# Sheaf message passing and four graph convolutions over one edge list

A Trainium2 kernel in raw Bass, and a series of changes to it. Each change is traced through the code, then its result is given.

The edges are cut into `NB` bodies of 1024, held as 8 columns of 128, and the Vector engine computes for each body the range of 128-node windows that its `dst` values span. A histogram of node degrees is summed in `bank[0]` from one-hot matmuls, then the sheaf pass runs: Pool gathers source rows, PE, ACT and Vector build two messages per edge, one summed by window in `agg` and one scattered with accumulate into four DRAM accumulators `acc_src`. Four further passes gather table rows, sum them by window with one-hot matmuls in `bank[0]`, and apply the dense layers between passes. Every engine has its own stream, and hand-written semaphore counts order them: `sum_done` and `sum_copied` for `bank[7]` and `sums`, `gathered` and `ix_ready` for the two halves of `g`, and `scattered` for each accumulator.

## The inputs

The reference program's inputs, by name, type and shape:

~~~text
x: float32 [12500, 16]
src: int32 [400000]
dst: int32 [400000]
edge_weight: float32 [400000]
L0_gnn_W1: float32 [64, 32]
L0_gnn_b1: float32 [64]
L0_gnn_W2: float32 [16, 64]
L0_gnn_b2: float32 [16]
L1_gnn_w0: float32 [16, 128]
L1_gnn_b0: float32 [128]
L1_gnn_w1: float32 [128, 128]
L1_gnn_b1: float32 [128]
L1_gnn_w2: float32 [128, 128]
L1_gnn_b2: float32 [128]
L1_gnn_w3: float32 [128, 16]
L1_gnn_b3: float32 [16]
~~~

## The kernel

This version passes the check below.

~~~python
from contextlib import ExitStack
import numpy as np
import concourse.bass as bass
from concourse import mybir
F32 = mybir.dt.float32
I32 = mybir.dt.int32
I16 = mybir.dt.int16
BF16 = mybir.dt.bfloat16
ALU = mybir.AluOpType
ACT = mybir.ActivationFunctionType
AX = mybir.AxisListType
P = 128
U = 8
BE = U * P
Q = 4
NREG = 3
def build(nc, x, src, dst, edge_weight, W1, b1, W2, b2, w0, c0, w1, c1, w2, c2, w3, c3, out):
    N, D = x.shape
    E = src.shape[0]
    H0 = W1.shape[0]
    HID = w1.shape[0]
    NW = -(-N // P)
    NP = NW * P
    PADN = NP - 1
    LASTN = N - (NW - 1) * P
    NT = -(-E // (2 * BE)) * 2 * U
    NB = NT // U
    CH = -(-(NT + 2 * U) // P)
    CT = CH * P
    FT = E // P
    FC = FT // P
    LASTT = FT - FC * P
    NBR = CT // U
    DT = 2 * D
    assert E % P == 0 and FC == CH - 1 and D == 16 and 2 * H0 == P and HID == P and LASTN < P
    with ExitStack() as ctx:
        def sb(name, shape, dt=F32):
            return ctx.enter_context(nc.sbuf_tensor(name, shape, dt))
        def sem(name):
            return ctx.enter_context(nc.semaphore(name))
        def dram(name, shape, dt=F32):
            return nc.dram_tensor(name, shape, dt, kind="Internal").ap()
        src_flat = dram("src_flat", (CT * P,))
        dst_flat = dram("dst_flat", (CT * P,))
        rng_dram = dram("rng_dram", (2, NBR))
        tab_sheaf = dram("tab_sheaf", (NP, DT))
        tab_gcn = [dram("tab_gcn0", (NP, D)), dram("tab_gcn1", (NP, HID)),
                   dram("tab_gcn2", (NP, HID)), dram("tab_gcn3", (NP, D))]
        acc_src = [dram(f"acc_src{q}", (NP + P, D)) for q in range(Q)]
        iota = sb("iota", [P, NP], I16)
        nodeid = sb("nodeid", [P, NW])
        ident = sb("ident", [P, P])
        later = sb("later", [P, P])
        trash = sb("trash", [P, 1])
        srcT = sb("srcT", [P, CT])
        dstT = sb("dstT", [P, CT])
        whT = sb("whT", [P, CT])
        srcI = sb("srcI", [P, CT], I32)
        big = sb("big", [P, NP])
        agg = sb("agg", [P, NW, D + 1])
        xin = sb("xin", [P, NW, D])
        y = sb("y", [P, NW, D])
        hn = sb("hn", [P, NW, DT])
        g = sb("g", [P, 2, U, HID])
        oh = sb("oh", [P, U, P])
        ix = sb("ix", [P, 2, U], I32)
        six = sb("six", [P, 2, U], I32)
        sums = sb("sums", [P, 2, U, D])
        rng = sb("rng", [1, NBR, NREG], I32)
        rrow = sb("rrow", [1, 2, NBR])
        rint = sb("rint", [1, 2, NBR], I32)
        rcnt = sb("rcnt", [1, 3, NBR])
        bmm = sb("bmm", [P, 2, 4])
        w1T = sb("w1T", [2 * D, P])
        w2T = sb("w2T", [P, 2 * D])
        wn1 = sb("wn1", [P, 2 * D])
        wn2 = sb("wn2", [D, P])
        b1c = sb("b1c", [P, 1])
        b2r = sb("b2r", [P, 2 * D])
        wg = [sb("wg0", [D, HID]), sb("wg1", [HID, HID]), sb("wg2", [HID, HID]), sb("wg3", [HID, D])]
        cg = [sb(f"cg{k}", [HID, 1]) for k in range(3)]
        c3r = sb("c3r", [P, D])
        xt = sb("xt", [P, U, 2 * D + 1])
        st = sb("st", [P, 4, NW])
        dinv = sb("dinv", [P, NW])
        dinv2 = sb("dinv2", [P, NW])
        sm = sb("sm", [P, 8, U, 2])
        dots = sb("dots", [P, U, 7])
        nat = [big[:, a * CT:(a + 1) * CT] for a in range(3)]
        bodies = big[0:NBR // 4, 0:4 * BE]
        NTH = NT // 2
        digit = [big[:, a * NTH:(a + 1) * NTH].bitcast(BF16) for a in range(4)]
        digit_i = [big[:, 4 * NTH + a * NT:4 * NTH + (a + 1) * NT].bitcast(I32) for a in range(2)]
        hist = [g[:, a].rearrange("p u f -> p (u f)").bitcast(BF16)[:, 0:U * (P + NW)] for a in range(2)]
        off = [0]
        def carve(n):
            off[0] += n
            return big[:, off[0] - n:off[0]]
        drow = [carve(BE) for _ in range(2)]
        srow = [carve(BE) for _ in range(2)]
        ohT = carve(BE)
        eq = carve(BE)
        eqm = carve(BE)
        hid = carve(BE)
        xT = carve(BE)
        prod = carve(U * 7 * D)
        uv = carve(U * 2 * D)
        q1 = carve(U * 2 * D)
        q2 = carve(U * 2 * D)
        msg_d = carve(U * (D + 1)).rearrange("p (u f) -> p u f", f=D + 1)
        msg_s = carve(U * D).rearrange("p (u f) -> p u f", f=D)
        assert off[0] <= NP
        sc = [big[:, k * NW * D:(k + 1) * NW * D].rearrange("p (w f) -> p w f", f=D) for k in range(Q)]
        wide = big[:].rearrange("p (w f) -> p w f", f=HID)
        NU = 7 if NW % 7 == 0 else 2
        z = sb("z", [P, NU, HID])
        zT = sb("zT", [P, NU, P])
        zR = sb("zR", [P, NU, P])
        assert NW % NU == 0
        bank = [ctx.enter_context(nc.psum_tensor(f"bank{k}", [P, 512], F32)) for k in range(8)]
        pT = [bank[1], bank[2]]
        pH = [bank[3], bank[4]]
        consts_dma = sem("consts_dma")
        x_in = sem("x_in")
        iota_done = sem("iota_done")
        pads_set = sem("pads_set")
        nat_in = sem("nat_in")
        nat_f = sem("nat_f")
        flat_out = sem("flat_out")
        turned = sem("turned")
        turned_out = sem("turned_out")
        bodies_in = sem("bodies_in")
        mm_done = sem("mm_done")
        mm_out = sem("mm_out")
        mm_in = sem("mm_in")
        rng_done = sem("rng_done")
        hist_oh = [sem("hist_oh0"), sem("hist_oh1")]
        hist_mm = [sem("hist_mm0"), sem("hist_mm1")]
        hist_end = sem("hist_end")
        wt_in = sem("wt_in")
        wt_turned = sem("wt_turned")
        zeroed = sem("zeroed")
        acc_zero = sem("acc_zero")
        need_root = sem("need_root")
        root_done = sem("root_done")
        tab_ready = [sem(f"tab_ready{p}") for p in range(5)]
        tab_out = [sem(f"tab_out{p}") for p in range(5)]
        ix_ready = [sem(f"ix_ready{p}") for p in range(5)]
        gathered = [[sem(f"gathered{p}_{h}") for h in range(2)] for p in range(5)]
        oh_ready = [sem(f"oh_ready{p}") for p in range(5)]
        agg_done = [sem(f"agg_done{p}") for p in range(5)]
        row_in = [sem("row_in0"), sem("row_in1")]
        ohT_ready = sem("ohT_ready")
        xd_done = sem("xd_done")
        rows_done = sem("rows_done")
        xt_ready = sem("xt_ready")
        xT_done = sem("xT_done")
        xT_copied = sem("xT_copied")
        hid_done = sem("hid_done")
        hid_copied = sem("hid_copied")
        uv_done = sem("uv_done")
        msg_ready = sem("msg_ready")
        sum_done = sem("sum_done")
        sum_copied = sem("sum_copied")
        pool_steps = sem("pool_steps")
        pe_steps = sem("pe_steps")
        dve_steps = sem("dve_steps")
        scattered = [sem(f"scattered{q}") for q in range(Q)]
        acc_in = sem("acc_in")
        z_ready = [sem(f"z_ready{k}") for k in range(3)]
        zT_done = [sem(f"zT_done{k}") for k in range(3)]
        zT_copied = [sem(f"zT_copied{k}") for k in range(3)]
        zH_done = [sem(f"zH_done{k}") for k in range(3)]
        zR_copied = [sem(f"zR_copied{k}") for k in range(3)]
        zW_done = [sem(f"zW_done{k}") for k in range(3)]
        y_ready = sem("y_ready")
        stored = sem("stored")
        GF = [DT, D, HID, HID, D]
        AF = [D + 1, D, HID, HID, D]
        tables = [tab_sheaf] + tab_gcn
        def rows(t, f):
            return t.rearrange("(w p) f -> p w f", p=P)
        def turn_groups():
            for a in range(3):
                for c in range(0, CH, 4):
                    yield a, c, min(4, CH - c)
        def gview(p, h):
            flat = g[:, h].rearrange("p u f -> p (u f)")
            return flat[:, 0:U * GF[p]].rearrange("p (u f) -> p u f", f=GF[p])
        def window_sums(p):
            return wide if AF[p] == HID else agg[:, :, 0:AF[p]]
        def visits(eng, b):
            first = eng.value_load(rng[0:1, bass.ds(b, 1), 0:1], min_val=0, max_val=NB * NW - 1)
            end = eng.value_load(rng[0:1, bass.ds(b, 1), 1:2], min_val=1, max_val=NB * NW)
            shift = eng.value_load(rng[0:1, bass.ds(b, 1), 2:3], min_val=-NB * NW, max_val=NW - 1)
            return first, end, shift
        def window(w):
            return nc.s_assert_within(w, 0, NW - 1, skip_runtime_bounds_check_because=(
                "a body's visits go from the window of its least dst to that of its greatest"))
        def roots(act, k):
            v = (st[:, 1, :], st[:, 2, :], st[:, 2, :], st[:, 1, :])[k]
            act.wait_ge(need_root, k + 1)
            act.activation(v, v, ACT.Sqrt).then_inc(root_done, 1)
        block = ctx.enter_context(nc.Block())
        @block.sync
        def _(sp):
            sp.wait_ge(pads_set, 1)
            for a, t in enumerate((src, dst, edge_weight)):
                to = nat[a] if a == 2 else nat[a].bitcast(I32)
                to = to.rearrange("t (c p) -> t c p", p=P)
                sp.dma_start(to[:, 0:FC, :], t[0:FC * P * P].rearrange("(c t p) -> t c p", c=FC, p=P)).then_inc(nat_in, 16)
                sp.dma_start(to[0:LASTT, FC, :], t[FC * P * P:E].rearrange("(t p) -> t p", p=P)).then_inc(nat_in, 16)
            sp.dma_start(xin[:, 0:NW - 1, :], rows(x[0:(NW - 1) * P], D)).then_inc(x_in, 16)
            sp.dma_start(xin[0:LASTN, NW - 1, :], x[(NW - 1) * P:N]).then_inc(x_in, 16)
            sp.dma_start(wn1[0:H0, 0:2 * D], W1).then_inc(wt_in, 16)
            sp.dma_start(wn1[H0:P, 0:D], W1[:, D:2 * D]).then_inc(wt_in, 16)
            sp.dma_start(wn1[H0:P, D:2 * D], W1[:, 0:D]).then_inc(wt_in, 16)
            sp.dma_start(wn2[:, 0:H0], W2).then_inc(wt_in, 16)
            sp.dma_start(wn2[:, H0:P], W2).then_inc(wt_in, 16)
            sp.dma_start(b1c[0:H0, :], b1.rearrange("(h o) -> h o", o=1)).then_inc(consts_dma, 16)
            sp.dma_start(b1c[H0:P, :], b1.rearrange("(h o) -> h o", o=1)).then_inc(consts_dma, 16)
            sp.dma_start(b2r[:, 0:D], b2.partition_broadcast(P)).then_inc(consts_dma, 16)
            sp.dma_start(b2r[:, D:2 * D], b2.partition_broadcast(P)).then_inc(consts_dma, 16)
            for k, w in enumerate((w0, w1, w2, w3)):
                sp.dma_start(wg[k][:], w).then_inc(consts_dma, 16)
            for k, c in enumerate((c0, c1, c2)):
                sp.dma_start(cg[k][:], c.rearrange("(h o) -> h o", o=1)).then_inc(consts_dma, 16)
            sp.dma_start(c3r[:], c3.partition_broadcast(P)).then_inc(consts_dma, 16)
            sp.wait_ge(zeroed, 1)
            for q in range(Q):
                sp.dma_start(rows(acc_src[q][0:NP], D), y[:]).then_inc(acc_zero, 16)
                sp.dma_start(acc_src[q][NP:NP + P], y[:, 0, :]).then_inc(acc_zero, 16)
            sp.wait_ge(nat_f, 1)
            for a, t in ((0, src_flat), (1, dst_flat)):
                sp.dma_start(t.rearrange("(c t p) -> t c p", c=CH, p=P),
                             nat[a].rearrange("t (c p) -> t c p", p=P)).then_inc(flat_out, 16)
            sp.wait_ge(flat_out, 32)
            sp.wait_ge(turned_out, 3 * -(-CH // 4))
            sp.dma_start(bodies, dst_flat.rearrange("(r e) -> r e", e=4 * BE)).then_inc(bodies_in, 16)
            sp.wait_ge(mm_done, 1)
            sp.dma_start(rng_dram.rearrange("k (r c) -> r k c", c=4), bmm[0:NBR // 4]).then_inc(mm_out, 16)
            sp.wait_ge(mm_out, 16)
            sp.dma_start(rrow[:], rng_dram.rearrange("(o k) b -> o k b", o=1)).then_inc(mm_in, 16)
            sp.wait_ge(tab_ready[0], 1)
            sp.dma_start(rows(tab_sheaf, DT), hn[:]).then_inc(tab_out[0], 16)
            def row_loads(b, h):
                for to, t in ((drow[h], dst_flat), (srow[h], src_flat)):
                    sp.dma_start(to, t[bass.ds(b * BE, BE)].partition_broadcast(P)).then_inc(row_in[h], 16)
            row_loads(0, 0)
            row_loads(1, 1)
            with sp.Fori(0, NB // 2) as i:
                for h in range(2):
                    b = 2 * i + h
                    sp.wait_ge(rows_done, b + 1)
                    row_loads(b + 2, h)
            for q in range(Q):
                sp.wait_ge(scattered[q], 16 * (U // Q) * NB)
            for h in range(2):
                sp.wait_ge(row_in[h], 32 * (NB // 2 + 1))
            sp.wait_ge(agg_done[0], 1)
            for q in range(Q):
                sp.dma_start(sc[q], rows(acc_src[q][0:NP], D)).then_inc(acc_in, 16)
            for p in range(1, 5):
                sp.wait_ge(tab_ready[p], 1)
                sp.dma_start(rows(tables[p], GF[p]), window_sums(p)).then_inc(tab_out[p], 16)
            sp.wait_ge(y_ready, 1)
            sp.dma_start(rows(out[0:(NW - 1) * P], D), y[:, 0:NW - 1, :]).then_inc(stored, 16)
            sp.dma_start(out[(NW - 1) * P:N], y[0:LASTN, NW - 1, :]).then_inc(stored, 16)
            sp.wait_ge(stored, 32)
        @block.gpsimd
        def _(pool):
            pool.iota(iota[:], [[1, NP]], base=0, channel_multiplier=0).then_inc(iota_done, 1)
            pool.iota(nodeid[:], [[P, NW]], base=0, channel_multiplier=1,
                      allow_small_or_imprecise_dtypes=True).then_inc(iota_done, 1)
            pool.iota(trash[:], [[0, 1]], base=NP, channel_multiplier=1,
                      allow_small_or_imprecise_dtypes=True).then_inc(iota_done, 1)
            pool.memset(ident[:], 0.0).then_inc(iota_done, 1)
            pool.memset(later[:], 0.0).then_inc(iota_done, 1)
            pool.wait_ge(iota_done, 5)
            pool.affine_select(out=ident[:], in_=ident[:], compare_op=ALU.not_equal, fill=1.0, base=0,
                               pattern=[[-1, P]], channel_multiplier=1).then_inc(iota_done, 1)
            pool.affine_select(out=later[:], in_=later[:], compare_op=ALU.is_ge, fill=1.0, base=0,
                               pattern=[[1, P]], channel_multiplier=-1).then_inc(iota_done, 1)
            def gather(p, h):
                for u in range(U):
                    pool.indirect_dma_start(gview(p, h)[:, u, :], None, tables[p],
                                            bass.IndirectOffsetOnAxis(ap=ix[:, h, u:u + 1], axis=0)
                                            ).then_inc(gathered[p][h], 16)
            pool.wait_ge(acc_zero, 32 * Q)
            pool.wait_ge(tab_out[0], 16)
            pool.wait_ge(ix_ready[0], 1)
            gather(0, 0)
            with pool.Fori(0, NB // 2) as i:
                for h in range(2):
                    b = 2 * i + h
                    pool.wait_ge(ix_ready[0], b + 2)
                    pool.sem_inc(pool_steps, 1)
                    gather(0, 1 - h)
                    pool.wait_ge(sum_copied, b + 1)
                    pool.sem_inc(pool_steps, 1)
                    for u in range(U):
                        pool.wait_ge(scattered[u % Q], 16 * ((U // Q) * b + u // Q))
                        pool.sem_inc(pool_steps, 1)
                        pool.indirect_dma_start(acc_src[u % Q],
                                                bass.IndirectOffsetOnAxis(ap=six[:, h, u:u + 1], axis=0),
                                                sums[:, h, u, :], None, compute_op=ALU.add
                                                ).then_inc(scattered[u % Q], 16)
            for p in range(1, 5):
                pool.wait_ge(tab_out[p], 16)
                with pool.Fori(0, NB // 2) as i:
                    for h in range(2):
                        b = 2 * i + h
                        pool.wait_ge(ix_ready[p], b + 1)
                        pool.sem_inc(pool_steps, 1)
                        gather(p, h)
        @block.tensor
        def _(pe):
            pe.wait_ge(iota_done, 7)
            pe.wait_ge(wt_in, 80)
            pe.transpose(bank[7][0:2 * D, 0:P], wn1[:], ident[:])
            pe.transpose(bank[7][:, P:P + D], wn2[:], ident[0:D, 0:D]).then_inc(wt_turned, 1)
            pe.wait_ge(nat_f, 1)
            for k, (a, c, n) in enumerate(turn_groups()):
                if k >= 2:
                    pe.wait_ge(turned_out, k - 1)
                for j in range(n):
                    mm = pe.transpose(bank[1 + k % 2][:, j * P:(j + 1) * P],
                                      nat[a][:, (c + j) * P:(c + j + 1) * P], ident[:])
                mm.then_inc(turned, 1)
            pe.wait_ge(zeroed, 1)
            pe.matmul(bank[0][:, 0:NW], ident[:], y[:, 0:NW, 0], start=True, stop=False)
            with pe.Fori(0, NB) as b:
                for a in range(2):
                    pe.wait_ge(hist_oh[a], b + 1)
                    lo = hist[a][:, 0:U * P].rearrange("p (u n) -> p u n", n=P)
                    hi = hist[a][:, U * P:].rearrange("p (u n) -> p u n", n=NW)
                    for u in range(U):
                        mm = pe.matmul(bank[0][:, 0:NW], lo[:, u, :], hi[:, u, :], start=False, stop=False)
                    mm.then_inc(hist_mm[a], 1)
            pe.matmul(bank[0][:, 0:NW], ident[:], y[:, 0:NW, 0], start=False, stop=True).then_inc(hist_end, 1)
            def sum_at_dst(p, rhs, first, end):
                with pe.Fori(first, end) as v:
                    pe.wait_ge(oh_ready[p], v + 1)
                    for u in range(U):
                        mm = pe.matmul(bank[0][:, 0:AF[p]], oh[:, u, :], rhs[:, u, :],
                                       start=(u == 0), stop=(u == U - 1))
                    mm.then_inc(agg_done[p], 1)
            pe.wait_ge(consts_dma, 16 * 12)
            pe.wait_ge(rng_done, 1)
            xtf = xt[:]
            with pe.Fori(0, NB // 2) as i:
                for h in range(2):
                    b = 2 * i + h
                    first, end, shift = visits(pe, b)
                    with pe.Fori(first, end) as v:
                        w = window(v + shift)
                        pe.wait_ge(ohT_ready, v + 1)
                        for u in range(U):
                            mm = pe.matmul(bank[5][:, u * (D + 1):(u + 1) * (D + 1)], ohT[:, u * P:(u + 1) * P],
                                           hn[:, bass.ds(w, 1), 0:D + 1], start=True, stop=True)
                        mm.then_inc(xd_done, 1)
                    pe.wait_ge(xt_ready, b + 1)
                    for k in range(2):
                        for u in range(4 * k, 4 * k + 4):
                            mm = pe.transpose(pT[k][0:2 * D, (u % 4) * P:(u % 4 + 1) * P],
                                              xtf[:, u, 0:2 * D], ident[:])
                        mm.then_inc(xT_done, 1)
                    for k in range(2):
                        pe.wait_ge(xT_copied, 2 * b + k + 1)
                        pe.matmul(pH[k][:], w1T[:], xT[0:2 * D, k * 512:(k + 1) * 512],
                                  start=True, stop=True).then_inc(hid_done, 1)
                    for k in range(2):
                        pe.wait_ge(hid_copied, 2 * b + k + 1)
                        for u in range(4 * k, 4 * k + 4):
                            mm = pe.matmul(bank[6][:, u * 2 * D:(u + 1) * 2 * D], hid[:, u * P:(u + 1) * P],
                                           w2T[:], start=True, stop=True)
                    mm.then_inc(uv_done, 1)
                    pe.wait_ge(msg_ready, b + 1)
                    pe.wait_ge(sum_copied, b)
                    for u in range(U):
                        mm = pe.matmul(bank[7][:, u * D:(u + 1) * D], eq[:, u * P:(u + 1) * P],
                                       msg_s[:, u, :], start=True, stop=True)
                    mm.then_inc(sum_done, 1)
                    sum_at_dst(0, msg_d, first, end)
            def between(k, wait_first):
                for s in range(NW // NU):
                    fin = D if k == 0 else HID
                    pe.wait_ge(z_ready[k], s + 1)
                    for j in range(NU):
                        mm = pe.transpose(bank[1 + j // 4][0:fin, (j % 4) * P:(j % 4 + 1) * P],
                                          z[:, j, 0:fin], ident[:])
                    mm.then_inc(zT_done[k], 1)
                    if k == 0:
                        pe.wait_ge(zT_copied[k], s + 1)
                        for j in range(NU):
                            mm = pe.matmul(bank[3 + j // 4][:, (j % 4) * P:(j % 4 + 1) * P], wg[0][:],
                                           zT[0:D, j, :], start=True, stop=True)
                        mm.then_inc(zH_done[k], 1)
                    pe.wait_ge(zR_copied[k], s + 1)
                    fout = HID if k < 2 else D
                    for j in range(NU):
                        mm = pe.matmul(bank[5 + j // 4][:, (j % 4) * P:(j % 4) * P + fout], zR[:, j, :],
                                       wg[k + 1][:], start=True, stop=True)
                    mm.then_inc(zW_done[k], 1)
            for p in range(1, 5):
                with pe.Fori(0, NB // 2) as i:
                    for h in range(2):
                        b = 2 * i + h
                        first, end, shift = visits(pe, b)
                        pe.wait_ge(gathered[p][h], 16 * U * (i + 1))
                        pe.sem_inc(pe_steps, 1)
                        sum_at_dst(p, gview(p, h), first, end)
                if p < 4:
                    between(p - 1, p)
        @block.scalar
        def _(act):
            for k, (a, c, n) in enumerate(turn_groups()):
                act.wait_ge(turned, k + 1)
                to = (srcT, dstT, whT)[a][:, c * P:(c + n) * P]
                if a == 2:
                    act.mul(to, bank[1 + k % 2][:, 0:n * P], 0.5).then_inc(turned_out, 1)
                else:
                    act.copy(to, bank[1 + k % 2][:, 0:n * P]).then_inc(turned_out, 1)
            roots(act, 0)
            roots(act, 1)
            act.wait_ge(consts_dma, 16 * 12)
            with act.Fori(0, NB // 2) as i:
                for h in range(2):
                    b = 2 * i + h
                    for k in range(2):
                        act.wait_ge(xT_done, 2 * b + k + 1)
                        act.copy(xT[0:2 * D, k * 512:(k + 1) * 512], pT[k][0:2 * D, :]).then_inc(xT_copied, 1)
                    for k in range(2):
                        act.wait_ge(hid_done, 2 * b + k + 1)
                        act.activation(hid[:, k * 512:(k + 1) * 512], pH[k][:], ACT.Relu,
                                       bias=b1c[:, 0:1]).then_inc(hid_copied, 1)
                    act.wait_ge(sum_done, b + 1)
                    for q in range(Q):
                        act.wait_ge(scattered[q], 16 * (U // Q) * b)
                    act.copy(sums[:, h].rearrange("p u f -> p (u f)"),
                             bank[7][:, 0:U * D]).then_inc(sum_copied, 1)
            roots(act, 2)
            roots(act, 3)
            for k in range(3):
                for s in range(NW // NU):
                    act.wait_ge(zT_done[k], s + 1)
                    for t in range(-(-NU // 4)):
                        n = min(4, NU - 4 * t)
                        if k == 0:
                            last = act.copy(zT[0:D, 4 * t:4 * t + n, :].rearrange("p u f -> p (u f)"),
                                            bank[1 + t][0:D, 0:n * P])
                        else:
                            last = act.activation(zR[:, 4 * t:4 * t + n, :].rearrange("p u f -> p (u f)"),
                                                  bank[1 + t][:, 0:n * P], ACT.Relu, bias=cg[k][:, 0:1])
                    if k == 0:
                        last.then_inc(zT_copied[k], 1)
                        act.wait_ge(zH_done[k], s + 1)
                        for t in range(-(-NU // 4)):
                            n = min(4, NU - 4 * t)
                            last = act.activation(zR[:, 4 * t:4 * t + n, :].rearrange("p u f -> p (u f)"),
                                                  bank[3 + t][:, 0:n * P], ACT.Relu, bias=cg[0][:, 0:1])
                    last.then_inc(zR_copied[k], 1)
        @block.vector
        def _(dve):
            for a in range(2):
                dve.memset(nat[a].bitcast(I32)[:, FC * P:CT], PADN)
            dve.memset(nat[2][:, FC * P:CT], 0.0)
            dve.memset(xin[:], 0.0)
            dve.drain().then_inc(pads_set, 1)
            dve.memset(y[:], 0.0)
            dve.memset(agg[:], 0.0)
            dve.memset(hn[:], 0.0)
            dve.drain().then_inc(zeroed, 1)
            dve.wait_ge(nat_in, 96)
            for a in range(2):
                last = dve.tensor_copy(nat[a], nat[a].bitcast(I32))
            last.then_inc(nat_f, 1)
            dve.wait_ge(wt_turned, 1)
            dve.tensor_copy(w1T[:], bank[7][0:2 * D, 0:P])
            dve.memset(w2T[:], 0.0)
            dve.drain()
            dve.tensor_copy(w2T[0:H0, 0:D], bank[7][0:H0, P:P + D])
            dve.tensor_copy(w2T[H0:P, D:2 * D], bank[7][H0:P, P:P + D])
            def layernorm(xs, to, k):
                m, v = st[:, 0, :], st[:, 1, :]
                dve.tensor_reduce(m, xs, AX.X, ALU.add)
                dve.drain()
                dve.tensor_scalar(m, m, 1.0 / D, None, ALU.mult)
                dve.drain()
                dve.tensor_tensor(to, xs, m.unsqueeze(2).to_broadcast([P, NW, D]), ALU.subtract)
                dve.drain()
                dve.tensor_tensor(agg[:, :, 0:D], to, to, ALU.mult)
                dve.drain()
                dve.tensor_reduce(v, agg[:, :, 0:D], AX.X, ALU.add)
                dve.drain()
                dve.tensor_scalar(v, v, 1.0 / D, 1e-5, ALU.mult, ALU.add)
                root(v, k)
                dve.tensor_tensor(to, to, v.unsqueeze(2).to_broadcast([P, NW, D]), ALU.mult)
                dve.drain()
                dve.tensor_scalar(to, to, 0.0, None, ALU.max)
                dve.drain()
            def root(v, k):
                dve.drain().then_inc(need_root, 1)
                dve.wait_ge(root_done, k + 1)
                dve.reciprocal(v, v)
                dve.drain()
            dve.wait_ge(x_in, 32)
            layernorm(xin[:], hn[:, :, 0:D], 0)
            dve.wait_ge(turned_out, 3 * -(-CH // 4))
            dve.tensor_copy(srcI[:], srcT[:])
            dve.wait_ge(bodies_in, 16)
            bv = bodies.rearrange("r (c e) -> r c e", e=BE)
            dve.tensor_reduce(bmm[0:NBR // 4, 0, :], bv, AX.X, ALU.min)
            dve.tensor_reduce(bmm[0:NBR // 4, 1, :], bv, AX.X, ALU.max)
            dve.drain().then_inc(mm_done, 1)
            dve.wait_ge(mm_in, 16)
            dve.tensor_copy(rint[:], rrow[:])
            dve.drain()
            dve.tensor_scalar(rint[:], rint[:], 7, None, ALU.arith_shift_right)
            dve.drain()
            dve.tensor_tensor(rcnt[:, 0, :], rint[:, 1, :], rint[:, 0, :], ALU.subtract)
            dve.memset(rcnt[:, 2, :], 0.0)
            dve.drain()
            dve.tensor_scalar(rcnt[:, 0, :], rcnt[:, 0, :], 1.0, None, ALU.add)
            dve.drain()
            dve.tensor_tensor_scan(rcnt[:, 1, :], rcnt[:, 2, :], rcnt[:, 0, :], 0.0, ALU.add, ALU.add)
            dve.drain()
            dve.tensor_tensor(rcnt[:, 2, :], rcnt[:, 1, :], rcnt[:, 0, :], ALU.subtract)
            dve.tensor_copy(rng[:, :, 1], rcnt[:, 1, :])
            dve.drain()
            dve.tensor_copy(rng[:, :, 0], rcnt[:, 2, :])
            dve.tensor_tensor(rng[:, :, 2], rint[:, 0, :], rcnt[:, 2, :], ALU.subtract)
            dve.drain().then_inc(rng_done, 1)
            for a, t in enumerate((srcT, dstT)):
                dve.tensor_copy(digit_i[0], t[:, 0:NT])
                dve.drain()
                dve.tensor_scalar(digit_i[1], digit_i[0], 7, None, ALU.arith_shift_right)
                dve.drain()
                dve.tensor_copy(digit[2 * a + 1], digit_i[1])
                dve.drain()
                dve.tensor_scalar(digit_i[1], digit_i[0], P - 1, None, ALU.bitwise_and)
                dve.drain()
                dve.tensor_copy(digit[2 * a], digit_i[1])
                dve.drain()
            with dve.Fori(0, NB) as b:
                for a in range(2):
                    dve.wait_ge(hist_mm[a], b)
                    for k, n, o in ((0, P, 0), (1, NW, U * P)):
                        d = digit[2 * a + k][:, bass.ds(b * U, U)].unsqueeze(2).to_broadcast([P, U, n])
                        to = hist[a][:, o:o + U * n].rearrange("p (u n) -> p u n", n=n)
                        last = dve.tensor_tensor(to, iota[:, 0:n].unsqueeze(1).to_broadcast([P, U, n]), d, ALU.is_equal)
                    last.then_inc(hist_oh[a], 1)
            dve.wait_ge(hist_end, 1)
            dis = hn[:, :, D]
            dve.tensor_scalar(st[:, 2, :], bank[0][:, 0:NW], 1e-5, None, ALU.max)
            root(st[:, 2, :], 1)
            dve.tensor_copy(dis, st[:, 2, :])
            dve.memset(agg[:], 0.0)
            dve.drain().then_inc(tab_ready[0], 1)
            def next_indices(p, b, h):
                dve.tensor_copy(ix[:, h, :], srcI[:, bass.ds(b * U, U)]).then_inc(ix_ready[p], 1)
            dve.wait_ge(consts_dma, 16 * 12)
            next_indices(0, 0, 0)
            next_indices(0, 1, 1)
            v4 = prod.rearrange("p (u k f) -> p u k f", k=7, f=D)
            uv4 = uv.rearrange("p (u s f) -> p u s f", s=2, f=D)
            q14 = q1.rearrange("p (u s f) -> p u s f", s=2, f=D)
            q24 = q2.rearrange("p (u s f) -> p u s f", s=2, f=D)
            with dve.Fori(0, NB // 2) as i:
                for h in range(2):
                    b = 2 * i + h
                    first, end, shift = visits(dve, b)
                    dve.memset(xt[:, :, D:2 * D + 1], 0.0)
                    dve.wait_ge(row_in[h], 32 * (i + 1))
                    dve.sem_inc(dve_steps, 1)
                    with dve.Fori(first, end) as v:
                        w = window(v + shift)
                        dve.tensor_scalar(ohT, drow[h], nodeid[:, bass.ds(w, 1)], None,
                                          ALU.is_equal).then_inc(ohT_ready, 1)
                        dve.wait_ge(xd_done, v + 1)
                        dve.tensor_tensor(xt[:, :, D:2 * D + 1],
                                          bank[5][:, 0:U * (D + 1)].rearrange("p (u f) -> p u f", f=D + 1),
                                          xt[:, :, D:2 * D + 1], ALU.add)
                        dve.drain()
                    dve.wait_ge(gathered[0][h], 16 * U * (i + 1))
                    gv = gview(0, h)
                    dve.tensor_copy(xt[:, :, 0:D], gv[:, :, 0:D]).then_inc(xt_ready, 1)
                    e3 = eq.rearrange("p (u n) -> p u n", n=P)
                    m3 = eqm.rearrange("p (u n) -> p u n", n=P)
                    s8 = srcT[:, bass.ds(b * U, U)]
                    dve.tensor_tensor(e3, srow[h].rearrange("p (u n) -> p u n", n=P),
                                      s8.unsqueeze(2).to_broadcast([P, U, P]), ALU.is_equal)
                    dve.drain().then_inc(rows_done, 1)
                    dve.tensor_tensor(m3, e3, later[:].unsqueeze(1).to_broadcast([P, U, P]), ALU.mult)
                    dve.drain()
                    rep, tgt = sm[:, 6, :, 0], sm[:, 6, :, 1]
                    dve.tensor_reduce(rep, m3, AX.X, ALU.max)
                    dve.tensor_scalar(tgt, s8, trash[:, 0:1], -1.0, ALU.subtract, ALU.mult)
                    dve.drain()
                    dve.tensor_tensor(tgt, tgt, rep, ALU.mult)
                    dve.drain()
                    dve.tensor_tensor(six[:, h, :], tgt, s8, ALU.add)
                    dve.wait_ge(uv_done, b + 1)
                    dve.tensor_tensor(uv.rearrange("p (u f) -> p u f", f=2 * D),
                                      bank[6][:, 0:U * 2 * D].rearrange("p (u f) -> p u f", f=2 * D),
                                      b2r[:].unsqueeze(1).to_broadcast([P, U, 2 * D]), ALU.add)
                    dve.drain()
                    xs, xd = xt[:, :, 0:D], xt[:, :, D:2 * D]
                    uu, vv = uv4[:, :, 0, :], uv4[:, :, 1, :]
                    x2 = xt[:, :, 0:2 * D].rearrange("p u (s f) -> p u s f", f=D)
                    dve.tensor_tensor(v4[:, :, 0:2, :], uv4, uv4, ALU.mult)
                    dve.tensor_tensor(v4[:, :, 2:4, :], uv4, x2, ALU.mult)
                    dve.tensor_tensor(v4[:, :, 4, :], vv, xs, ALU.mult)
                    dve.tensor_tensor(v4[:, :, 5, :], uu, xd, ALU.mult)
                    dve.tensor_tensor(v4[:, :, 6, :], uu, vv, ALU.mult)
                    dve.drain()
                    dve.tensor_reduce(dots[:], v4, AX.X, ALU.add)
                    dve.drain()
                    r, t1, t2, t3 = sm[:, 0], sm[:, 1], sm[:, 2], sm[:, 3]
                    dve.tensor_scalar(r, dots[:, :, 0:2], 1e-24, -0.5, ALU.max, ALU.mult)
                    dve.drain()
                    dve.reciprocal(r, r)
                    dve.drain()
                    dve.tensor_tensor(t1, dots[:, :, 2:4], r, ALU.mult)
                    dve.drain()
                    dve.tensor_tensor(t2, t1, dots[:, :, 6:7].to_broadcast([P, U, 2]), ALU.mult)
                    dve.drain()
                    dve.tensor_tensor(t2, t2, dots[:, :, 4:6], ALU.add)
                    dve.drain()
                    dve.tensor_tensor(t3[:, :, 0], t2[:, :, 1], r[:, :, 0], ALU.mult)
                    dve.tensor_tensor(t3[:, :, 1], t2[:, :, 0], r[:, :, 1], ALU.mult)
                    dve.drain()
                    dve.tensor_tensor(q14, uv4, t1.unsqueeze(3).to_broadcast([P, U, 2, D]), ALU.mult)
                    dve.tensor_tensor(q24, uv4, t3.unsqueeze(3).to_broadcast([P, U, 2, D]), ALU.mult)
                    dve.drain()
                    dve.tensor_tensor(msg_d[:, :, 0:D], q14[:, :, 0, :], q24[:, :, 1, :], ALU.add)
                    dve.tensor_tensor(msg_s, q14[:, :, 1, :], q24[:, :, 0, :], ALU.add)
                    dve.drain()
                    dve.tensor_tensor(msg_d[:, :, 0:D], msg_d[:, :, 0:D], xs, ALU.add)
                    dve.tensor_tensor(msg_s, msg_s, xd, ALU.add)
                    dve.drain()
                    dve.tensor_tensor(msg_d[:, :, 0:D], msg_d[:, :, 0:D],
                                      gv[:, :, D:D + 1].to_broadcast([P, U, D]), ALU.mult)
                    dve.tensor_tensor(msg_s, msg_s, xt[:, :, 2 * D:2 * D + 1].to_broadcast([P, U, D]), ALU.mult)
                    dve.tensor_copy(msg_d[:, :, D], whT[:, bass.ds(b * U, U)])
                    dve.drain().then_inc(msg_ready, 1)
                    next_indices(0, b + 2, h)
                    d8 = dstT[:, bass.ds(b * U, U)].unsqueeze(2).to_broadcast([P, U, P])
                    with dve.Fori(first, end) as v:
                        w = window(v + shift)
                        dve.tensor_tensor(oh[:], iota[:, bass.ds(w * P, P)].unsqueeze(1).to_broadcast([P, U, P]),
                                          d8, ALU.is_equal).then_inc(oh_ready[0], 1)
                        dve.wait_ge(agg_done[0], v + 1)
                        to = agg[:, bass.ds(w, 1), :].rearrange("p w f -> p (w f)")
                        dve.tensor_tensor(to, bank[0][:, 0:D + 1], to, ALU.add)
                        dve.drain()
            dve.wait_ge(acc_in, 16 * Q)
            dve.tensor_tensor(sc[0], sc[0], sc[1], ALU.add)
            dve.tensor_tensor(sc[2], sc[2], sc[3], ALU.add)
            dve.drain()
            dve.tensor_tensor(sc[0], sc[0], sc[2], ALU.add)
            dve.drain()
            dve.tensor_tensor(sc[0], sc[0], agg[:, :, 0:D], ALU.add)
            deg, pos = st[:, 2, :], st[:, 3, :]
            dve.tensor_scalar(deg, agg[:, :, D], 2.0, 2.0, ALU.mult, ALU.add)
            dve.drain()
            dve.tensor_tensor(sc[0], sc[0], dis.unsqueeze(2).to_broadcast([P, NW, D]), ALU.mult)
            dve.tensor_scalar(pos, deg, 0.0, None, ALU.is_gt)
            dve.drain()
            dve.tensor_tensor(sc[0], sc[0], hn[:, :, 0:D], ALU.add)
            dve.tensor_tensor(deg, deg, pos, ALU.mult)
            dve.drain()
            dve.tensor_scalar(sc[0], sc[0], 0.0, None, ALU.max)
            dve.tensor_tensor(deg, deg, pos, ALU.subtract)
            dve.drain()
            dve.tensor_tensor(y[:], xin[:], sc[0], ALU.add)
            dve.tensor_scalar(deg, deg, 1.0, None, ALU.add)
            root(deg, 2)
            dve.tensor_tensor(dinv[:], deg, pos, ALU.mult)
            dve.drain()
            dve.tensor_scalar(dinv2[:], dinv[:], 2.0, None, ALU.mult)
            layernorm(y[:], xin[:], 3)
            t0 = agg[:, :, 0:D]
            dve.tensor_tensor(t0, xin[:], dinv2[:].unsqueeze(2).to_broadcast([P, NW, D]), ALU.mult)
            dve.drain().then_inc(tab_ready[1], 1)
            def scaled(s, p, n, f):
                return dinv[:, n:n + NU].unsqueeze(2).to_broadcast([P, NU, f])
            for p in range(1, 5):
                ws = window_sums(p)
                next_indices(p, 0, 0)
                next_indices(p, 1, 1)
                dve.wait_ge(tab_out[p], 16)
                with dve.Fori(0, NB // 2) as i:
                    for h in range(2):
                        b = 2 * i + h
                        first, end, shift = visits(dve, b)
                        with dve.Fori(first, end) as v:
                            w = window(v + shift)
                            for u in range(U):
                                one = dve.tensor_scalar(oh[:, u, :], iota[:, bass.ds(w * P, P)],
                                                        dstT[:, bass.ds(b * U + u, 1)], whT[:, bass.ds(b * U + u, 1)],
                                                        ALU.is_equal, ALU.mult)
                            one.then_inc(oh_ready[p], 1)
                            dve.wait_ge(agg_done[p], v + 1)
                            to = ws[:, bass.ds(w, 1), :].rearrange("p w f -> p (w f)")
                            dve.tensor_tensor(to, bank[0][:, 0:AF[p]], to, ALU.add)
                            dve.drain()
                        next_indices(p, b + 2, h)
                if p == 4:
                    break
                k = p - 1
                fin, fout = AF[p], AF[p + 1]
                nxt = window_sums(p + 1)
                for s in range(NW // NU):
                    n = s * NU
                    dve.tensor_tensor(z[:, :, 0:fin], ws[:, n:n + NU, :],
                                      dinv[:, n:n + NU].unsqueeze(2).to_broadcast([P, NU, fin]),
                                      ALU.mult).then_inc(z_ready[k], 1)
                    dve.wait_ge(zW_done[k], s + 1)
                    for t in range(-(-NU // 4)):
                        m = min(4, NU - 4 * t)
                        o = n + 4 * t
                        dve.tensor_tensor(nxt[:, o:o + m, :],
                                          bank[5 + t][:, 0:m * P].rearrange("p (u f) -> p u f", f=P)[:, :, 0:fout],
                                          dinv2[:, o:o + m].unsqueeze(2).to_broadcast([P, m, fout]), ALU.mult)
                dve.drain().then_inc(tab_ready[p + 1], 1)
            dve.tensor_tensor(xin[:], agg[:, :, 0:D], dinv[:].unsqueeze(2).to_broadcast([P, NW, D]), ALU.mult)
            dve.drain()
            dve.tensor_tensor(xin[:], xin[:], c3r[:].unsqueeze(1).to_broadcast([P, NW, D]), ALU.add)
            dve.drain()
            dve.tensor_tensor(y[:], y[:], xin[:], ALU.add)
            dve.drain().then_inc(y_ready, 1)
_INS = ['x', 'src', 'dst', 'edge_weight', 'L0_gnn_W1', 'L0_gnn_b1', 'L0_gnn_W2', 'L0_gnn_b2',
        'L1_gnn_w0', 'L1_gnn_b0', 'L1_gnn_w1', 'L1_gnn_b1', 'L1_gnn_w2', 'L1_gnn_b2', 'L1_gnn_w3', 'L1_gnn_b3']
def kernel(**inputs):
    import numpy as _np
    import concourse.bacc as _bacc
    from concourse import mybir as _mybir
    from concourse.bass_utils import run_bass_kernel_spmd as _run
    nc = _bacc.Bacc("TRN2", target_bir_lowering=False, num_devices=1)
    arrays, args = {}, []
    for name in _INS:
        a = _np.ascontiguousarray(inputs[name])
        arrays[f"in_{name}"] = a
        args.append(nc.dram_tensor(f"in_{name}", a.shape, _mybir.dt.from_np(a.dtype), kind="ExternalInput").ap())
    out = nc.dram_tensor("out_0", inputs["x"].shape, _mybir.dt.float32, kind="ExternalOutput").ap()
    build(nc, *args, out)
    r = _run(nc, [arrays], core_ids=[0])
    return r.results[0]["out_0"]
~~~

## The check

Each version is built for the chip and then run in the instruction-level simulator with its race detector on. The run must end, and the outputs must be finite and agree with the reference within bounds. A version can fail by a data race (a PSUM bank conflict among them), a semaphore race, a deadlock, NaN or inf, wrong values, a read of memory that it has not written, or a refusal by the build. The simulator fills memory that was never written with NaN and refuses most reads of bytes that still belong to an earlier tile.

## Change 1, to the kernel above

~~~diff
--- before.py
+++ after.py
@@ -13,6 +13,7 @@
 U = 8
 BE = U * P
 Q = 4
+FILL = 32
 NREG = 3
 def build(nc, x, src, dst, edge_weight, W1, b1, W2, b2, w0, c0, w1, c1, w2, c2, w3, c3, out):
     N, D = x.shape
@@ -424,6 +425,7 @@
             roots(act, 0)
             roots(act, 1)
             act.wait_ge(consts_dma, 16 * 12)
+            act.sem_inc(sum_copied, 1)
             with act.Fori(0, NB // 2) as i:
                 for h in range(2):
                     b = 2 * i + h
@@ -436,7 +438,7 @@
                                        bias=b1c[:, 0:1]).then_inc(hid_copied, 1)
                     act.wait_ge(sum_done, b + 1)
                     for q in range(Q):
-                        act.wait_ge(scattered[q], 16 * (U // Q) * b)
+                        act.wait_ge(scattered[q], FILL + 16 * (U // Q) * b)
                     act.copy(sums[:, h].rearrange("p u f -> p (u f)"),
                              bank[7][:, 0:U * D]).then_inc(sum_copied, 1)
             roots(act, 2)
@@ -544,7 +546,7 @@
                 dve.drain()
             with dve.Fori(0, NB) as b:
                 for a in range(2):
-                    dve.wait_ge(hist_mm[a], b)
+                    dve.wait_ge(hist_mm[a], b + 1)
                     for k, n, o in ((0, P, 0), (1, NW, U * P)):
                         d = digit[2 * a + k][:, bass.ds(b * U, U)].unsqueeze(2).to_broadcast([P, U, n])
                         to = hist[a][:, o:o + U * n].rearrange("p (u n) -> p u n", n=n)
~~~

The change has ACT raise `sum_copied` once before its loop, adds `FILL` to ACT's wait on `scattered[q]`, and makes the Vector histogram wait for `hist_mm[a]` at `b + 1`. Two things are to be checked: whether `hist_mm[a]` can reach 1 before the first `hist_oh[a]` is raised, and whether `scattered[q]` can reach `FILL` before ACT's first copy into `sums`.

`hist_mm[a]` is raised by `mm.then_inc(hist_mm[a], 1)`, on the last of PE's eight matmuls for half `a`. In front of them stands `pe.wait_ge(hist_oh[a], b + 1)`. `hist_oh[a]` is raised by Vector's last compare, which now stands behind `dve.wait_ge(hist_mm[a], b + 1)`. At `b = 0`, `a = 0` both counts are 0: Vector needs `hist_mm[0]` at 1, PE needs `hist_oh[0]` at 1, and each raise lies behind the other's wait. ACT stays in `roots(act, 1)`, since `need_root` reaches 2 only after `hist_end`, and Pool stays at `tab_out[0]`.

`scattered[q]` carries a second fault. ACT's early raise lets Pool pass `sum_copied` at 1 for body 0; two scatters per accumulator then bring `scattered[q]` to 32, equal to `FILL`, by reading `sums[:, 0]` before ACT's first copy. ACT's raise and Pool's gathers both come after the histogram loop, so the deadlock in that loop is met first.

Verdict: it deadlocks.

Result: the version deadlocked.

~~~text
DeadlockException: Deadlock detected!
simulate(): machine quiescent with 38 timeline(s) still parked — deadlock:
  core 0 I-171: parked on SemWait { wait: SyncWait { sync_type: semaphore, id: 130, ant_name: Some("tab_out0"), wait_mode: sem_ge_imm, wait_value: Some(16), wait_reg: None }, receive_overhead_ns: 8 }
  core 0 I-2440: parked on SemWait { wait: SyncWait { sync_type: semaphore, id: 123, ant_name: Some("need_root"), wait_mode: sem_ge_imm, wait_value: Some(2), wait_reg: None }, receive_overhead_ns: 8 }
  core 0 I-2442: parked on DeviceAcquire { device: Engine { engine: Activation, component: WAIT_STAGE }, role: OTHER, parts: DeviceParts { mask: 65535, mode: 0 } }
[cut]
~~~

## Change 2, to the kernel above

~~~diff
--- before.py
+++ after.py
@@ -13,6 +13,7 @@
 U = 8
 BE = U * P
 Q = 4
+FILL = 32
 NREG = 3
 def build(nc, x, src, dst, edge_weight, W1, b1, W2, b2, w0, c0, w1, c1, w2, c2, w3, c3, out):
     N, D = x.shape
@@ -140,7 +141,6 @@
         wt_in = sem("wt_in")
         wt_turned = sem("wt_turned")
         zeroed = sem("zeroed")
-        acc_zero = sem("acc_zero")
         need_root = sem("need_root")
         root_done = sem("root_done")
         tab_ready = [sem(f"tab_ready{p}") for p in range(5)]
@@ -226,10 +226,6 @@
             for k, c in enumerate((c0, c1, c2)):
                 sp.dma_start(cg[k][:], c.rearrange("(h o) -> h o", o=1)).then_inc(consts_dma, 16)
             sp.dma_start(c3r[:], c3.partition_broadcast(P)).then_inc(consts_dma, 16)
-            sp.wait_ge(zeroed, 1)
-            for q in range(Q):
-                sp.dma_start(rows(acc_src[q][0:NP], D), y[:]).then_inc(acc_zero, 16)
-                sp.dma_start(acc_src[q][NP:NP + P], y[:, 0, :]).then_inc(acc_zero, 16)
             sp.wait_ge(nat_f, 1)
             for a, t in ((0, src_flat), (1, dst_flat)):
                 sp.dma_start(t.rearrange("(c t p) -> t c p", c=CH, p=P),
@@ -254,7 +250,7 @@
                     sp.wait_ge(rows_done, b + 1)
                     row_loads(b + 2, h)
             for q in range(Q):
-                sp.wait_ge(scattered[q], 16 * (U // Q) * NB)
+                sp.wait_ge(scattered[q], FILL + 16 * (U // Q) * NB)
             for h in range(2):
                 sp.wait_ge(row_in[h], 32 * (NB // 2 + 1))
             sp.wait_ge(agg_done[0], 1)
@@ -286,7 +282,10 @@
                     pool.indirect_dma_start(gview(p, h)[:, u, :], None, tables[p],
                                             bass.IndirectOffsetOnAxis(ap=ix[:, h, u:u + 1], axis=0)
                                             ).then_inc(gathered[p][h], 16)
-            pool.wait_ge(acc_zero, 32 * Q)
+            pool.wait_ge(zeroed, 1)
+            for q in range(Q):
+                pool.dma_start(rows(acc_src[q][0:NP], D), y[:]).then_inc(scattered[q], 16)
+                pool.dma_start(acc_src[q][NP:NP + P], y[:, 0, :]).then_inc(scattered[q], 16)
             pool.wait_ge(tab_out[0], 16)
             pool.wait_ge(ix_ready[0], 1)
             gather(0, 0)
@@ -296,10 +295,10 @@
                     pool.wait_ge(ix_ready[0], b + 2)
                     pool.sem_inc(pool_steps, 1)
                     gather(0, 1 - h)
-                    pool.wait_ge(sum_copied, b + 1)
+                    pool.wait_ge(sum_copied, b + 2)
                     pool.sem_inc(pool_steps, 1)
                     for u in range(U):
-                        pool.wait_ge(scattered[u % Q], 16 * ((U // Q) * b + u // Q))
+                        pool.wait_ge(scattered[u % Q], FILL + 16 * ((U // Q) * b + u // Q))
                         pool.sem_inc(pool_steps, 1)
                         pool.indirect_dma_start(acc_src[u % Q],
                                                 bass.IndirectOffsetOnAxis(ap=six[:, h, u:u + 1], axis=0),
@@ -329,6 +328,8 @@
                 mm.then_inc(turned, 1)
             pe.wait_ge(zeroed, 1)
             pe.matmul(bank[0][:, 0:NW], ident[:], y[:, 0:NW, 0], start=True, stop=False)
+            for a in range(2):
+                pe.sem_inc(hist_mm[a], 1)
             with pe.Fori(0, NB) as b:
                 for a in range(2):
                     pe.wait_ge(hist_oh[a], b + 1)
@@ -376,7 +377,7 @@
                                            w2T[:], start=True, stop=True)
                     mm.then_inc(uv_done, 1)
                     pe.wait_ge(msg_ready, b + 1)
-                    pe.wait_ge(sum_copied, b)
+                    pe.wait_ge(sum_copied, b + 1)
                     for u in range(U):
                         mm = pe.matmul(bank[7][:, u * D:(u + 1) * D], eq[:, u * P:(u + 1) * P],
                                        msg_s[:, u, :], start=True, stop=True)
@@ -424,6 +425,7 @@
             roots(act, 0)
             roots(act, 1)
             act.wait_ge(consts_dma, 16 * 12)
+            act.sem_inc(sum_copied, 1)
             with act.Fori(0, NB // 2) as i:
                 for h in range(2):
                     b = 2 * i + h
@@ -436,7 +438,7 @@
                                        bias=b1c[:, 0:1]).then_inc(hid_copied, 1)
                     act.wait_ge(sum_done, b + 1)
                     for q in range(Q):
-                        act.wait_ge(scattered[q], 16 * (U // Q) * b)
+                        act.wait_ge(scattered[q], FILL + 16 * (U // Q) * b)
                     act.copy(sums[:, h].rearrange("p u f -> p (u f)"),
                              bank[7][:, 0:U * D]).then_inc(sum_copied, 1)
             roots(act, 2)
@@ -544,7 +546,7 @@
                 dve.drain()
             with dve.Fori(0, NB) as b:
                 for a in range(2):
-                    dve.wait_ge(hist_mm[a], b)
+                    dve.wait_ge(hist_mm[a], b + 1)
                     for k, n, o in ((0, P, 0), (1, NW, U * P)):
                         d = digit[2 * a + k][:, bass.ds(b * U, U)].unsqueeze(2).to_broadcast([P, U, n])
                         to = hist[a][:, o:o + U * n].rearrange("p (u n) -> p u n", n=n)
~~~

The change moves the zero fill of `acc_src` to Pool's queue, counts it on `scattered[q]` in place of `acc_zero`, and starts `sum_copied` and `hist_mm` one higher with their waits shifted. Two things are to be checked: whether both fills of `acc_src[q]` have landed before its first scatter, and whether each shifted wait on `sum_copied` and `hist_mm` still names the same copy or matmul.

After `pool.wait_ge(zeroed, 1)` Pool issues two fills per `acc_src[q]`, each raising `scattered[q]` by 16. The first scatter into `acc_src[q]`, at `b = 0` and `u = q`, waits for `FILL`, 32, which needs all 16 increments of both fills. Each later scatter waits for 16 more per earlier one. SP's final wait and ACT's wait are raised by the same 32, and ACT's at `b = 0` is met by the fills alone, which need only `zeroed`.

`sum_copied` is 1 before the first copy and `b + 2` after body `b`'s. Pool's `b + 2` therefore names the copy of body `b`, and PE's `b + 1` that of body `b - 1`; at `b = 0` ACT's raise before its loop meets PE's wait. `hist_mm[a]` is set to 1 by `pe.sem_inc(hist_mm[a], 1)` ahead of PE's loop and grows by 1 a body. Vector's `b + 1` names the matmuls of body `b - 1`, and at `b = 0` it passes before any `hist_oh[a]`.

Verdict: it passes the check.

Result: the version passed the check.

## Change 3, to the kernel above

~~~diff
--- before.py
+++ after.py
@@ -376,7 +376,7 @@
                                            w2T[:], start=True, stop=True)
                     mm.then_inc(uv_done, 1)
                     pe.wait_ge(msg_ready, b + 1)
-                    pe.wait_ge(sum_copied, b)
+                    pe.wait_ge(sum_copied, b + 1)
                     for u in range(U):
                         mm = pe.matmul(bank[7][:, u * D:(u + 1) * D], eq[:, u * P:(u + 1) * P],
                                        msg_s[:, u, :], start=True, stop=True)
~~~

The change raises the count of `sum_copied` for which PE waits before its matmuls into `bank[7]` from `b` to `b + 1`. Two things are to be checked: whether `sum_copied` can reach `b + 1` before PE raises `sum_done` for body `b`, and whether the matmuls of body `b` overwrite `bank[7]` only after ACT has copied the body before.

`sum_copied` starts at 0, and ACT raises it by 1 with each copy out of `bank[7]`. In front of that copy stands `act.wait_ge(sum_done, b + 1)`. PE raises `sum_done` on the last of its eight matmuls into `bank[7]`, and these now stand behind `pe.wait_ge(sum_copied, b + 1)`. At `b = 0` PE needs `sum_copied` at 1; ACT gives it only after `sum_done` reaches 1; that raise lies behind PE's wait. The circle of two closes.

The other engines stop behind it. Vector has raised `msg_ready` and waits for `agg_done[0]`, which PE raises in `sum_at_dst` further down. Pool waits at `pool.wait_ge(sum_copied, b + 1)`, and SP waits for `rows_done` at 2.

To overwrite `bank[7]` safely, body `b` needs copies of bodies 0 to `b - 1`, which is `b` copies. The count `b + 1` contains these, so no uncopied sum can be overwritten. It also demands the copy of the very matmuls it holds back, so body 0 never finishes.

Verdict: it deadlocks.

Result: the version deadlocked.

~~~text
DeadlockException: Deadlock detected!
simulate(): machine quiescent with 37 timeline(s) still parked — deadlock:
  Core 0: PE waits for ACT, ACT waits for PE.
  The program has branches, so an instruction said to be still to come may never run.
  Core 0: PE is stuck at I-871 (Matmult, kernel.py:381): sum_copied (Sem173) is 0 and must be >= 1. ACT I-2472 (TensorCopy, kernel.py:440) would add 1, but comes 3 instructions after I-2467, where ACT is stuck; 1 more instruction would add to it.
  Core 0: ACT is stuck at I-2467 (Regis
~~~

## Change 4, on top of change 2

~~~diff
--- before.py
+++ after.py
@@ -377,7 +377,7 @@
                                            w2T[:], start=True, stop=True)
                     mm.then_inc(uv_done, 1)
                     pe.wait_ge(msg_ready, b + 1)
-                    pe.wait_ge(sum_copied, b + 1)
+                    pe.wait_ge(sum_copied, b)
                     for u in range(U):
                         mm = pe.matmul(bank[7][:, u * D:(u + 1) * D], eq[:, u * P:(u + 1) * P],
                                        msg_s[:, u, :], start=True, stop=True)
~~~

The change lowers the count of `sum_copied` for which PE waits before its matmuls into `bank[7]` from `b + 1` to `b`, while ACT still raises that semaphore once before its loop. Two things are to be checked: whether the matmuls of body `b` are ordered after ACT's copy of body `b - 1` out of `bank[7]`, and whether Pool's wait for `b + 2` covers the copy into `sums[:, h]`.

ACT raises `sum_copied` to 1 before its loop and by 1 with each copy, so PE's wait for `b` guarantees only `b - 1` copies, those of bodies 0 to `b - 2`. The copy of body `b - 1` is ordered by another line. Before its `bank[7]` matmuls PE passes `pe.wait_ge(hid_copied, 2 * b + k + 1)` with `k = 1`, a count of `2 * b + 2`. ACT raises `hid_copied` twice a body, so that count is its second ReLU of body `b`. Two `xT` copies and two ReLUs stand behind the copy of body `b - 1`, and by the Trainium skill, "PSUM — Partial Sum Buffer", ScalarE's queue is strict FIFO. The read of `bank[7]` therefore precedes the new matmuls.

Pool still runs `pool.wait_ge(sum_copied, b + 2)`. One early raise and `b + 1` copies make `b + 2`, so body `b`'s copy into `sums[:, h]` is complete. At `b = 0` that is 2, and the early raise alone does not reach it.

Verdict: it passes the check.

Result: the version passed the check.
